# A change to a kernel

A Trainium2 kernel in raw Bass. Each change is traced through the code before it is run; then its result is given, and at the end why.

## The inputs

The reference program's inputs, by name, type and shape:

~~~text
x: float32 [12500, 64]
src: int32 [212500]
dst: int32 [212500]
edge_attr_64: float32 [212500, 64]
L0_gnn_W: float32 [64, 128]
L0_gnn_attn_l: float32 [2, 64]
L0_gnn_attn_r: float32 [2, 64]
L0_gnn_bn_gamma: float32 [64]
L0_gnn_bn_beta: float32 [64]
L1_gnn_W1: float32 [64, 64]
L1_gnn_a1s: float32 [64]
L1_gnn_a1d: float32 [64]
L1_gnn_b1: float32 [64]
L1_gnn_W2: float32 [64, 64]
L1_gnn_a2s: float32 [64]
L1_gnn_a2d: float32 [64]
L1_gnn_b2: float32 [64]
L1_gnn_W3: float32 [64, 64]
L1_gnn_a3s: float32 [64]
L1_gnn_a3d: float32 [64]
L1_gnn_b3: float32 [64]
~~~

## The kernel

This version passes the check below. Parts that the changes do not touch are left out, as marked.

~~~python
from contextlib import ExitStack
import concourse.bass as bass
from concourse import mybir
F32 = mybir.dt.float32
I32 = mybir.dt.int32
BF16 = mybir.dt.bfloat16
ALU = mybir.AluOpType
ACT = mybir.ActivationFunctionType
AX = mybir.AxisListType
P = 128
D = 64
ROWS = 125
NB = P
CUTS = 5
Q = 16
CAP = P * Q
GROUP = 4
BANK = 512
CHUNKS = -(-Q // GROUP)
RING = 4
SLOPE = 0.2
EPS = 1e-5
BIG = float(2 ** 80)
ROW = D + 3
INTS = 4
FLOATS = 2
def bcast(ap, axis, count):
    wide = ap.unsqueeze(axis)
    shape = list(wide.shape)
    shape[axis] = count
    return wide.to_broadcast(shape)
def chunk_cols(g):
    return range(g * GROUP, min((g + 1) * GROUP, Q))
class Constants:
    def __init__(self, nc, ctx):
        def sb(name, shape, dt=F32):
            return ctx.enter_context(nc.sbuf_tensor(name, shape, dt))
        self.ident = sb("ident", [P, P])
        self.ones = sb("ones", [P, P])
        self.iota_nodes = sb("iota_nodes", [P, NB])
        self.lag = sb("lag", [P, P])
# ... lines 42 to 47 stand in the diff
    def sem(self, name):
        self.taken.append(self.nc.alloc_semaphore(name=name))
        return self.taken[-1]
# ... lines 51 to 54 left out
def wait_apart(eng, sem, value, passed):
    eng.wait_ge(sem, value)
    eng.sem_inc(passed, 1)
def own_steps(eng, chain, base=0):
    count = {}
    def step(ins, signal=None):
        signal, before = (chain, base) if signal is None else (signal, 0)
        count[id(signal)] = count.get(id(signal), 0) + 1
        ins.then_inc(signal, 1)
        eng.wait_ge(signal, before + count[id(signal)])
    step.taken = lambda: count[id(chain)]
    return step
def list_units(nc, con, dst, unit_ints, unit_floats, n_nodes, n_edges, make_nodes):
# ... lines 68 to 72 left out
    SUMS = 5
    assert rows * row_len == n_edges and dst.shape[0] >= groups * CAP
    assert SUMS * (per_part + 1) <= BANK and blocks <= groups <= P and groups < 256
    with ExitStack() as ctx:
        def sb(name, shape, dt=F32):
            return ctx.enter_context(nc.sbuf_tensor(name, shape, dt))
# ... lines 79 to 117 left out
        sem = con.sem
        dst_loaded, stored = sem("dst_loaded"), sem("list_stored")
# ... lines 120 to 125 left out
        with nc.Block() as block:
# ... lines 127 to 260 left out
            def _(te):
# ... lines 262 to 269 left out
                for c in range(per_part + 1):
                    ins = te.matmul(ps_sums[:, SUMS * c:SUMS * (c + 1)],
# ... lines 272 to 279 left out
        self.ve, self.n, self.step = ve, nodes, own_steps(ve, nodes.chain)
# ... lines 281 to 284 left out
        ve, n = self.ve, self.n
# ... lines 286 to 292 left out
        ve, n = self.ve, self.n
# ... lines 294 to 297 left out
        ve, n = self.ve, self.n
# ... lines 299 to 303 left out
class FirstNodes:
    def __init__(self, nc, con, ctx, x, x_nodes, attn_l, attn_r, w, table, heads):
        def sb(name, shape, dt=F32):
            return ctx.enter_context(nc.sbuf_tensor(name, shape, dt))
        def ps(name):
            return ctx.enter_context(nc.psum_tensor(name, [P, BANK], F32))
        sem = con.sem
        self.con, self.x, self.attn, self.w, self.table, self.heads = con, x, (attn_l, attn_r), w, table, heads
# ... lines 312 to 318 left out
        self.small = [sb(f"n0_small{k}", [ROWS, nb])[:, :] for k in range(3)]
# ... lines 320 to 329 left out
        self.turned, self.turned_copied, self.multiplied, self.products_copied, self.stored = (
            sem("n0_turned"), sem("n0_turned_copied"), sem("n0_multiplied"), sem("n0_products_copied"),
            sem("n0_stored"))
# ... lines 333 to 357 left out
        step = own_steps(ve, self.w_made)
# ... lines 359 to 407 left out
    def tensor(self, te, first, last):
        if first == 0:
            te.wait_ge(self.w_made, 5)
        for g in range(first, last):
            if g < self.groups:
# ... lines 413 to 416 left out
                for j in range(GROUP // 2):
                    b = g * GROUP + 2 * j
                    ins = te.transpose(self.ps_t[g % 2][:, j * ROWS:(j + 1) * ROWS],
# ... lines 420 to 422 left out
            if g >= 1:
# ... lines 424 to 426 left out
                for j in range(GROUP // 2):
                    at = 2 * j * self.width
                    ins = te.matmul(self.ps_o[(g - 1) % 2][0:ROWS, at:at + 2 * self.width],
# ... lines 430 to 443 left out
class MiddleNodes:
    def __init__(self, nc, con, ctx, x, gamma, beta, w, a_src, a_dst):
        def sb(name, shape, dt=F32):
            return ctx.enter_context(nc.sbuf_tensor(name, shape, dt))
        self.nc, self.con, self.x = nc, con, x
# ... lines 449 to 468 left out
    def run(self, h_rows, x_rows, table):
        nc, con, nb, chunks, groups = self.nc, self.con, self.nb, self.chunks, self.groups
# ... lines 471 to 482 left out
        with ExitStack() as ctx:
            def sb(name, shape, dt=F32):
                return ctx.enter_context(nc.sbuf_tensor(name, shape, dt))
# ... lines 486 to 505 left out
            turned, turned_copied, multiplied, products_scaled, stored = (
                sem("n1_turned"), sem("n1_turned_copied"), sem("n1_multiplied"), sem("n1_products_scaled"),
                sem("n1_stored"))
            with nc.Block() as block:
# ... lines 510 to 579 left out
                def _(ac):
# ... lines 581 to 593 left out
                    def scale_products(g):
# ... lines 595 to 597 left out
                        for j in range(GROUP):
                            b = g * GROUP + j
                            ins = ac.activation(rows_out[:, b, 1:ROW], ps_o[g % 2][0:ROWS, j * width:(j + 1) * width],
# ... lines 601 to 621 left out
                def _(te):
# ... lines 623 to 625 left out
                    for c in range(chunks):
                        te.wait_ge(h_loaded[c], 16)
                        for cols in wide(self.cols(c).start, self.cols(c).stop):
                            ins = sum_blocks(ps_mean, hs, cols, cols.start == 0, cols.stop == nb)
                    ins.then_inc(summed, 1)
                    for c in range(chunks):
                        te.wait_ge(squared, c + 1)
                        for cols in wide(self.cols(c).start, self.cols(c).stop):
                            ins = sum_blocks(ps_var, sq, cols, cols.start == 0, cols.stop == nb)
                    ins.then_inc(var_summed, 1)
                    te.wait_ge(w_made, 7)
                    for g in range(groups + 1):
                        if g < groups:
# ... lines 639 to 642 left out
                            for j in range(GROUP // 2):
                                b = g * GROUP + 2 * j
                                ins = te.transpose(ps_t[g % 2][:, j * ROWS:(j + 1) * ROWS],
                                                   hs[:, b:b + 2, :].rearrange("p t d -> p (t d)"),
                                                   con.ident[0:ROWS, 0:ROWS])
                            ins.then_inc(turned, 1)
                        if g >= 1:
# ... lines 650 to 652 left out
                            for j in range(GROUP // 2):
                                at = 2 * j * width
                                ins = te.matmul(ps_o[(g - 1) % 2][0:ROWS, at:at + 2 * width],
                                                h_t[(g - 1) % 2][:, j * ROWS:(j + 1) * ROWS], pair_w[:, :])
                            ins.then_inc(multiplied, 1)
def heads_layer(nc, con, name, units, src, dst, table, out, middle, edge_attr, attn_l, w_out):
# ... lines 659 to 663 left out
    PARTS = 3
    PAIRS = Q // 2
    TURN_BANKS = 2
    IN_PSUM = GROUP
    HALVED = (Q - IN_PSUM) // 3
    IOTA_AT = P
    assert HALVED == IN_PSUM
    RESULT_AT, PROJ_AT, CARRY_AT = heads * part, heads * part + NB, heads * part + NB + D
    MAX_AT = BANK // 2
    MAX_IN_AT = Q * PARTS * vals
    assert CARRY_AT + heads * part <= BANK and MAX_IN_AT + heads <= MAX_AT
    with ExitStack() as ctx:
        def sb(tag, shape, dt=F32):
            return ctx.enter_context(nc.sbuf_tensor(f"{name}_{tag}", shape, dt))
        def ps(tag):
            return ctx.enter_context(nc.psum_tensor(f"{name}_{tag}", [P, BANK], F32))
        def sem(tag):
            return con.sem(f"{name}_{tag}")
# ... lines 682 to 685 left out
        def before(h, by=1):
# ... lines 687 to 690 left out
        idx = ring(sb, "idx", [P, Q], I32)
        dst_ids = ring(sb, "dst_ids", [P, Q], I32)
        rows_in = ring(sb, "rows_in", [P, Q, row])
# ... lines 694 to 699 left out
        mask = sb("mask", [P, Q, NB], BF16)
# ... lines 701 to 735 left out
        int_loaded, idx_loaded, meta_loaded, own_loaded, gathered, stored, edges_loaded = (
            ring(sem, tag) for tag in ("int_loaded", "idx_loaded", "meta_loaded", "own_loaded",
                                      "gathered", "stored", "edges_loaded"))
# ... lines 739 to 744 stand in the diff
        local_made, onehot_built, turned, onehot_copied, mask_made, unit_used = (
            sem("local_made"), sem("onehot_built"), sem("turned"), sem("onehot_copied"), sem("mask_made"),
            sem("unit_used"))
        pairs_turned, pairs_copied, scored, scores_copied, scores_ready = (
            sem("pairs_turned"), sem("pairs_copied"), sem("scored"), sem("scores_copied"), sem("scores_ready"))
        masked_made, columns_maxed, maxima_turned = (
            sem("masked_made"), sem("columns_maxed"), sem("maxima_turned"))
        split_made, expanded, logits_made, weights_made, rescaled = (
            sem("split_made"), sem("expanded"), sem("logits_made"), sem("weights_made"), sem("rescaled"))
# ... lines 754 to 756 left out
        def last_round(eng):
            last = eng.value_load(con.last_unit[0:1, 0:1], min_val=0, max_val=unit_ints.shape[0] - 2 * RING)
            return eng.snap(last // RING)
        def unit_rounds(eng):
            return eng.snap(last_round(eng) + 1)
        with nc.Block() as block:
            @block.sync
            def _(sp):
                def node0_of(ints):
                    return sp.value_load(ints[0:1, 0:1], min_val=0, max_val=table.shape[0] - NB)
                def load_window(tile, array, edge0, loaded):
                    window = array[bass.ds(edge0, CAP)]
                    if len(array.shape) == 1:
                        sp.dma_start(tile[:, :], window.rearrange("(p t) -> p t", p=P)).then_inc(loaded, 16)
                    else:
                        sp.dma_start(tile[:, :, :], window.rearrange("(p t) d -> p t d", p=P)).then_inc(loaded, 16)
                def wait_used(sem, value, wait):
                    if wait:
                        wait_apart(sp, sem, value, passed_sp)
                def load_unit(u, h, k, wait):
                    wait_used(gathered[h], 16 * Q * k, wait)
                    load_int(u, h)
                    wait_apart(sp, int_loaded[h], 16 * k + 16, passed_sp)
                    node0 = node0_of(unit_int[h])
                    edge0 = sp.value_load(unit_int[h][0:1, 1:2], min_val=0, max_val=src.shape[0] - CAP)
                    load_edges(u, h, k, wait, node0, edge0)
                def load_int(u, h):
                    sp.dma_start(unit_int[h][:, :], unit_ints[bass.ds(u, 1), :]).then_inc(int_loaded[h], 16)
                def load_edges(u, h, k, wait, node0, edge0):
                    load_window(idx[h], src, edge0, idx_loaded[h])
                    wait_used(local_made, RING * k + h + 1 - RING, wait)
                    load_window(dst_ids[h], dst, edge0, meta_loaded[h])
                    sp.dma_start(unit_par[h][:, :], unit_floats[bass.ds(u, 1), :].to_broadcast([P, FLOATS])
                                 ).then_inc(meta_loaded[h], 16)
                    wait_used(unit_used, RING * k + h + 1 - RING, wait)
                    sp.dma_start(own[h][:, :], table[bass.ds(node0, NB), :]).then_inc(own_loaded[h], 16)
                    wait_used(rows_weighted, RING * k + h + 2 - RING, wait or h == RING - 1)
# ... lines 794 to 797 left out
                def store(u, h, k):
# ... lines 799 to 801 left out
                    wait_apart(sp, stored[before(h)], 16 * k + 32 + 16 * (h > 0), passed_sp)
                    wait_apart(sp, out_made, u + 4, passed_sp)
                    sp.dma_start(out[bass.ds(node0, NB), :], out_sb[h][:, :]).then_inc(stored[h], 16)
                for h in range(RING):
                    sp.sem_inc(stored[h], 32)
# ... lines 807 to 810 left out
                rounds = sp.snap(last + 1)
# ... lines 812 to 814 left out
                                 ).then_inc(w_loaded, 16)
                sp.dma_start(al[:, :], attn_l.rearrange("h d -> (h d)").partition_broadcast(P)
                             ).then_inc(w_loaded, 16)
# ... lines 818 to 823 stand in the diff
                        store(h - 2, h - 2, 0)
                with sp.Fori(0, last) as i:
                    for h in range(RING):
                        n = sp.snap(RING * i + RING + h)
                        load_unit(n + RING, h, i + 2, True)
                        store(sp.snap(RING * i + RING - 2 + h), before(h, 2), sp.snap(i + 1) if h >= 2 else i)
# ... lines 830 to 835 stand in the diff
                    wait_apart(sp, own_loaded[h], 16 * rounds + 16, passed_sp)
                    if h == 0:
                        wait_apart(sp, store_int_loaded[0], 32 * rounds + 16, passed_sp)
                    wait_apart(sp, edges_loaded[h], 16 * rounds + 16, passed_sp)
                    wait_apart(sp, stored[h], 16 * rounds + 32, passed_sp)
            @block.gpsimd
            def _(gp):
                rounds = unit_rounds(gp)
                def gather(h, t):
                    gp.indirect_dma_start(rows_in[h][:, t, :], None, table[:, :],
                                          bass.IndirectOffsetOnAxis(ap=idx[h][:, t:t + 1], axis=0)
                                          ).then_inc(gathered[h], 16)
                with gp.Fori(0, rounds) as i:
                    for h in range(RING):
                        gp.wait_ge(rows_taken[h], i + 1)
                        wait_apart(gp, idx_loaded[h], 16 * i + 16, passed_gp)
# ... lines 852 to 854 left out
            def _(ve):
                rounds = unit_rounds(ve)
                STEPS = 24
                for h in range(RING):
                    ve.sem_inc(rows_taken[h], 1)
# ... lines 860 to 870 left out
                def localize(k, h):
                    ve.wait_ge(meta_loaded[h], 32 * k + 32)
# ... lines 873 to 875 left out
                    ve.tensor_scalar(dst_local[:, :], dst_ids[h][:, :], unit_par[h][:, 0:1], None,
                                     ALU.subtract).then_inc(local_made, 1)
# ... lines 878 to 881 left out
                def take_rows(i, h, n):
                    ve.wait_ge(gathered[h], 16 * Q * i + 16 * Q)
# ... lines 884 to 889 left out
                def begin(i, h, step):
                    ve.wait_ge(own_loaded[h], 16 * i + 16)
                    step(ve.tensor_copy(node_vals[:, 0:heads], own[h][:, D + heads:row]))
                    ve.sem_inc(unit_used, 1)
                def head_max(n, hd, step):
# ... lines 895 to 902 left out
                    ve.sem_inc(columns_maxed, 1)
                def finish(n, step):
# ... lines 905 to 910 left out
                    ve.tensor_scalar(result[:, D:2 * D], acc[:, part:part + D], inverse[:, 1:2], None,
                                     ALU.mult).then_inc(result_made, 1)
# ... lines 913 to 981 left out
            def _(ac):
# ... lines 983 to 989 left out
                def copy_pairs(n):
                    ac.wait_ge(pairs_turned, n + 1)
                    for j0 in range(0, PAIRS, GROUP):
                        j1 = min(j0 + GROUP, PAIRS)
                        ins = ac.activation(
# ... lines 995 to 1027 left out
                def make_masked(n, hd):
                    for t in range(Q):
                        tile = ps_masked[hd][:, t, :] if t < IN_PSUM else masked[:, hd, t - IN_PSUM, :]
                        ins = ac.activation(tile, mask[:, t, :], ACT.Identity, bias=scores_sum[:, t, hd:hd + 1])
# ... lines 1032 to 1037 left out
                with ac.Fori(0, rounds) as i:
                    for h in range(RING):
# ... lines 1040 to 1054 left out
                        ac.activation(weights, logits[:, :, :], ACT.Exp).then_inc(weights_made, 1)
                        ac.activation(rescale[h][:, :], rescale[h][:, :], ACT.Exp).then_inc(rescaled, 1)
# ... lines 1057 to 1063 left out
            def _(te):
                rounds = unit_rounds(te)
                def turn_pairs(n, k, h):
# ... lines 1067 to 1069 left out
                    for j in range(PAIRS):
                        ins = te.transpose(ps_turn[j // GROUP][:, j % GROUP * P:(j % GROUP + 1) * P],
                                           edges[h][:, 2 * j:2 * j + 2, :].rearrange("p t d -> p (t d)"),
                                           con.ident[:, :])
                    ins.then_inc(pairs_turned, 1)
                def score_pairs(n):
# ... lines 1076 to 1078 left out
                    for j in range(PAIRS):
                        at = 2 * heads * j
                        ins = te.matmul(ps_scores[:, at:at + 2 * heads], pairs_t[:, j, :], pair_w[:, :])
                    ins.then_inc(scored, 1)
                def turn_onehot(n, h, chunks):
                    te.wait_ge(onehot_built, n + 1)
                    te.wait_ge(pairs_copied, n + 1)
                    for g in chunks:
                        if g >= TURN_BANKS:
                            te.wait_ge(onehot_copied, CHUNKS * n + g - TURN_BANKS + 1)
                        for t in chunk_cols(g):
                            ins = te.transpose(ps_turn[g % TURN_BANKS][0:NB, t % GROUP * P:(t % GROUP + 1) * P],
                                               onehot[h][:, t, :], con.ident[:, :])
                        ins.then_inc(turned, 1)
                def turn_result(n, h):
                    te.wait_ge(out_made, n + 1)
                    wait_apart(te, result_made, n + 1, passed_te)
                    te.matmul(carry_ps, shift_mat[before(h)][:, :], acc[:, :])
                    te.transpose(result_ps, result[:, :], con.ident[0:NB, 0:NB]).then_inc(result_turned, 1)
                def project(n):
                    te.wait_ge(result_copied, n + 1)
                    te.matmul(proj_ps, result_t[:, :], w_heads[:, :]).then_inc(projected, 1)
                def aggregate(n, h):
                    te.wait_ge(out_made, n + 2)
                    te.wait_ge(rows_weighted, n + 1)
                    for t in range(Q):
                        ins = te.matmul(acc_ps, onehot[h][:, t, :], weighted[:, t, :], start=t == 0, stop=t == Q - 1)
                    ins.then_inc(aggregated, 1)
                te.sem_inc(aggregated, 2)
# ... lines 1108 to 1113 left out
                with te.Fori(0, rounds) as i:
                    for h in range(RING):
# ... lines 1116 to 1120 left out
                        for hd in range(heads):
                            ins = te.transpose(ps_edge[0:NB, MAX_AT + hd * P:MAX_AT + (hd + 1) * P],
                                               column_max[:, hd, :], con.ident[:, :])
                        ins.then_inc(maxima_turned, 1)
                        turn_result(n, h)
                        te.wait_ge(split_made, n + 1)
                        for t in range(Q):
                            te.matmul(ps_edge[:, PARTS * vals * t:PARTS * vals * (t + 1)],
# ... lines 1129 to 1132 left out
                        project(n)
                        turn_pairs(n + 2, i + (h >= 2), before(h, 2))
                        aggregate(n, before(h))
                n = te.snap(RING * rounds)
                turn_result(n, 0)
                project(n)
                aggregate(n, RING - 1)
                turn_result(te.snap(n + 1), 1)
                project(te.snap(n + 1))
def plain_layer(nc, con, name, units, src, dst, table, out, bias, residual=None, last_rows=None, next_weights=None):
    unit_ints, unit_floats = units
    part = D + 1
    src_at, dst_at = part, part + 1
# ... lines 1146 to 1151 stand in the diff
    IOTA_AT, MROW_AT, MAX_AT, MAX_IN_AT = 0, P, 2 * P, 3 * P
    PROJ_AT, CARRY_AT = P, P
    with ExitStack() as ctx:
        def sb(tag, shape, dt=F32):
            return ctx.enter_context(nc.sbuf_tensor(f"{name}_{tag}", shape, dt))
        def ps(tag, banks=1):
            return ctx.enter_context(nc.psum_tensor(f"{name}_{tag}", [P, banks * BANK], F32))
        def sem(tag):
            return con.sem(f"{name}_{tag}")
# ... lines 1161 to 1166 left out
        def before(h, by=1):
            return (h - by) % RING
        unit_int = ring(sb, "unit_int", [1, INTS], I32)
        store_int = [sb(f"store_int{k}", [1, INTS], I32) for k in range(2)]
        unit_par = ring(sb, "unit_par", [P, FLOATS])
        idx = ring(sb, "idx", [P, Q], I32)
        dst_ids = ring(sb, "dst_ids", [P, Q], I32)
        rows_all = sb("rows_in", [P, RING, Q, ROW])
        rows_in = [rows_all[:, k, :, :] for k in range(RING)]
# ... lines 1176 to 1179 left out
        mask = two(sb, "mask", [P, Q, NB])
        score_sb = sb("score_sb", [P, THIRD, NB])
        small = sb("small", [P, Q - THIRD, NB])
        prob = two(sb, "prob", [P, Q, NB])
# ... lines 1184 to 1202 left out
        ps_score = ps("ps_score", -(-(Q - THIRD) * NB // BANK))
        ps_max, ps_er, ps_sums, ps_out = ps("ps_max"), ps("ps_er"), two(ps, "ps_sums"), ps("ps_out")
        score_ps = ps_score[:, 0:(Q - THIRD) * NB].rearrange("p (t n) -> p t n", n=NB)
        iota, max_row = (ps_max[:, at:at + NB] for at in (IOTA_AT, MROW_AT))
        maxima = ps_max[0:NB, MAX_AT:MAX_AT + P]
        er_row = ps_er[:, 0:NB]
        carried_max = ps_max[0:NB, MAX_IN_AT:MAX_IN_AT + 1]
# ... lines 1210 to 1230 stand in the diff
            last = eng.value_load(con.last_unit[0:1, 0:1], min_val=0, max_val=unit_ints.shape[0] - 2 * RING)
            return eng.snap(last // RING)
        def unit_rounds(eng):
            return eng.snap(last_round(eng) + 1)
        with nc.Block() as block:
            @block.sync
            def _(sp):
                def node0_of(ints):
                    return sp.value_load(ints[0:1, 0:1], min_val=0, max_val=table.shape[0] - NB)
                def load_window(tile, array, edge0, loaded):
                    sp.dma_start(tile[:, :], array[bass.ds(edge0, CAP)].rearrange("(p t) -> p t", p=P)
                                 ).then_inc(loaded, 16)
                def wait_used(sem, value, wait):
# ... lines 1244 to 1250 stand in the diff
                    edge0 = sp.value_load(unit_int[h][0:1, 1:2], min_val=0, max_val=src.shape[0] - CAP)
                    load_edges(u, h, k, wait, node0, edge0)
# ... lines 1253 to 1259 stand in the diff
                    sp.dma_start(unit_par[h][:, :], unit_floats[bass.ds(u, 1), :].to_broadcast([P, FLOATS])
                                 ).then_inc(meta_loaded[h], 16)
                    sp.dma_start(own[h][:, :], table[bass.ds(node0, NB), :]).then_inc(own_loaded[h], 16)
                def load_residual(n, h):
                    if residual is not None:
                        node0 = node0_of(unit_int[h])
                        if not isinstance(n, int) or n >= 2:
                            wait_apart(sp, out_made, n, passed_sp)
                        sp.dma_start(res_sb[h][:, :], residual[bass.ds(node0, NB), :]
                                     ).then_inc(res_loaded[h], 16)
# ... lines 1270 to 1272 left out
                def store(u, h, k):
# ... lines 1274 to 1280 left out
                        last0 = sp.value_load(store_int[h % 2][0:1, 3:4], min_val=0, max_val=2 * NB)
                    wait_apart(sp, stored[before(h)], k16 * k + 2 * k16 + k16 * (h > 0), passed_sp)
                    wait_apart(sp, out_made, u + OFF, passed_sp)
# ... lines 1284 to 1289 stand in the diff
                last = last_round(sp)
                rounds = sp.snap(last + 1)
                sp.dma_start(bias_sb[:, :], bias.partition_broadcast(NB)).then_inc(w_loaded, 16)
                if next_weights:
                    load_extended(sp, ext, *next_weights, w_loaded)
                for h in range(RING):
                    sp.sem_inc(stored[h], 32 * STORES)
                for h in range(RING - 2, RING):
                    sp.sem_inc(res_loaded[h], 16)
                for h in range(1, RING):
                    load_unit(h, h, 0, False)
                sp.wait_ge(int_loaded[0], 16)
# ... lines 1302 to 1306 left out
                with sp.Fori(0, last) as i:
                    for h in range(RING):
# ... lines 1309 to 1311 left out
                        store(sp.snap(RING * i + RING - 2 + h), before(h, 2), sp.snap(i + 1) if h >= 2 else i)
                for h in range(2, RING):
                    store(sp.snap(RING * last + h), h, last)
                for h in range(RING):
                    wait_apart(sp, idx_loaded[h], 16 * rounds + 16, passed_sp)
                    wait_apart(sp, meta_loaded[h], 32 * rounds + 32, passed_sp)
                    wait_apart(sp, own_loaded[h], 16 * rounds + 16, passed_sp)
                    if h == 0:
                        wait_apart(sp, store_int_loaded[0], 32 * rounds + 16, passed_sp)
                    wait_apart(sp, stored[h], 16 * STORES * rounds + 32 * STORES, passed_sp)
                if residual is not None:
                    sp.dma_start(out[N_OUT - NB:N_OUT, :], last_rows[NB:2 * NB, :]).then_inc(last_stored, 16)
                    sp.wait_ge(last_stored, 16)
            @block.gpsimd
            def _(gp):
                rounds = unit_rounds(gp)
# ... lines 1328 to 1336 stand in the diff
                        gp.wait_ge(aggregated, n + OFF - RING + 1)
                        wait_apart(gp, idx_loaded[h], 16 * i + 16, passed_gp)
                        for t in range(Q):
                            gather(h, t)
            @block.vector
# ... lines 1342 to 1347 stand in the diff
                step = own_steps(ve, state_set)
                step(ve.memset(acc_in[:, :], 0.0))
# ... lines 1350 to 1354 left out
                step(ve.memset(prob[1][:, :, :], 0.0))
                step(ve.memset(sums[0], 0.0))
                step(ve.tensor_copy(iota, con.iota_nodes[:, :]))
                if residual is not None:
                    step(ve.memset(res_sb[RING - 2][:, :], 0.0))
                    step(ve.memset(res_sb[RING - 1][:, :], 0.0))
                    ve.sem_inc(out_made, 1)
# ... lines 1362 to 1364 left out
                def localize(k, h):
                    ve.wait_ge(meta_loaded[h], 32 * k + 32)
                    ve.tensor_scalar(dst_local[:, :], dst_ids[h][:, :], unit_par[h][:, 0:1], None,
                                     ALU.subtract).then_inc(local_made, 1)
# ... lines 1369 to 1375 left out
                def finish(i, h, n, step):
# ... lines 1377 to 1385 left out
                    ve.scalar_tensor_tensor(result[:, :], acc[:, 1:part], inverse[:, 0:1], bias_sb[:, :],
                                            ALU.mult, ALU.add).then_inc(result_made, 1)
                    if residual is not None:
                        ve.wait_ge(result_made, n + 1)
                        ve.wait_ge(res_loaded[k], 16 * i + 16)
                        ve.wait_ge(stored[k], 16 * STORES * (i + 1 + (h >= 2)))
                        ve.tensor_tensor(out_sb[k][:, :], result[:, :], res_sb[k][:, :], ALU.add
                                         ).then_inc(out_made, 1)
                def begin_sums(h, n, step):
                    row = self_row[(h - 1) % 2]
                    ve.wait_ge(acc_turned, n + 1)
                    step(ve.tensor_tensor(acc_in[:, :], row[:, :], carried[h % 2], ALU.add))
                def make_shift(k, h):
                    ve.wait_ge(meta_loaded[h], 32 * k + 32)
                    ve.tensor_scalar(shift_mat[h % 2][:, :], con.lag[:, :], unit_par[h][0:NB, 1:2], None, ALU.is_equal)
                def begin(i, h, step):
# ... lines 1402 to 1404 left out
                    ve.wait_ge(own_loaded[h], 16 * i + 16)
                    step(ve.tensor_tensor(self_max[:, :], own[h][:, src_at:src_at + 1], own[h][:, dst_at:dst_at + 1],
                                          ALU.add))
                    step(ve.scalar_tensor_tensor(self_max[:, :], self_max[:, :], SLOPE, self_max[:, :],
                                                 ALU.mult, ALU.max))
                    step(ve.scalar_tensor_tensor(max_before[:, :], self_max[:, :], fresh[:, 0:1], carried_max,
                                                 ALU.mult, ALU.add))
# ... lines 1412 to 1431 stand in the diff
                    step(ve.tensor_reduce(max_unit[:, :], maxima, AX.X, ALU.max))
                    step(ve.scalar_tensor_tensor(max_unit[:, :], max_unit[:, :], SLOPE, max_unit[:, :],
# ... lines 1434 to 1445 stand in the diff
                with ve.Fori(0, rounds) as i:
                    for h in range(RING):
                        n = ve.snap(RING * i + h)
                        step = own_steps(ve, chain, ve.snap(n * STEPS))
# ... lines 1450 to 1455 left out
                n = ve.snap(RING * rounds)
                step = own_steps(ve, chain, ve.snap(n * STEPS))
                finish(rounds, 0, n, step)
                begin_sums(0, n, step)
                finish(rounds, 1, ve.snap(n + 1), step)
            @block.scalar
            def _(ac):
                rounds = unit_rounds(ac)
                def widen_er(n, k, h):
                    ac.wait_ge(own_loaded[h], 16 * k + 16)
                    if not isinstance(n, int):
# ... lines 1467 to 1473 left out
                def copy_out(i, h, n):
                    if residual is None:
                        k = before(h, 2)
                        ac.wait_ge(projected, n + 1)
# ... lines 1478 to 1507 stand in the diff
                    n = ac.snap(RING * rounds + h)
                    copy_result(n)
                    copy_out(rounds, h, n)
            @block.tensor
            def _(te):
                rounds = unit_rounds(te)
                def turn_er(n):
                    te.wait_ge(er_made, n + 1)
                    if not isinstance(n, int):
                        te.wait_ge(mask_made, n)
                    te.transpose(er_row, er_wide[:, :], con.ident[0:NB, 0:NB]).then_inc(er_turned, 1)
                def project(n):
                    if residual is None:
                        te.wait_ge(result_copied, n + 1)
                        te.matmul(ps_proj, result_t[:, :], ext[0][:, :]
                                  ).then_inc(projected, 1)
                def turn_result(n):
                    if residual is None:
                        te.wait_ge(out_made, n + 1)
                        wait_apart(te, result_made, n + 1, passed_te)
                        te.transpose(ps_result, result[:, :], con.ident[0:NB, 0:NB]).then_inc(result_turned, 1)
# ... lines 1529 to 1539 stand in the diff
                te.wait_ge(rows_set, 1)
                te.wait_ge(state_set, 13 if next_weights else 11)
                if next_weights:
                    te.wait_ge(w_made, 4)
                turn_er(0)
                with te.Fori(0, te.snap(RING // 2 * rounds)) as i:
                    for h in range(2):
# ... lines 1547 to 1571 stand in the diff
    groups = -(-n_edges // CAP)
    grid = -(-(blocks * groups + 2 * RING) // P) * P
    rows = n_nodes + NB
    def dram(name, shape, dt=F32):
        return nc.dram_tensor(name, shape, dt).ap()
    unit_ints, unit_floats = dram("unit_ints", (grid, INTS), I32), dram("unit_floats", (grid, FLOATS))
# ... lines 1578 to 1581 left out
    with ExitStack() as ctx:
        con = Constants(nc, ctx)
        con.pads = [t[n_nodes:rows, :] for t in [h_in, x_mid] + tables]
# ... lines 1585 to 1592 left out
        for k, (bias, following) in enumerate(plain):
            con.end_phase()
            plain_layer(nc, con, f"plain{k}", units, src, dst, tables[k], tables[k + 1] if following else out,
                        bias, residual=None if following else x_mid, last_rows=last_rows,
# ... lines 1597 to 1616 left out
~~~

## The check

Each version is built for the chip and then run in the instruction-level simulator with its race detector on. The run must end, and the outputs must be finite and agree with the reference within bounds. A version can fail by a data race, a semaphore race, a deadlock, NaN or inf, wrong values, a read of memory that it has not written, or a refusal by the build. The simulator fills memory that was never written with NaN and refuses most reads of bytes that still belong to an earlier tile. The race detector takes semaphore waits and drains, with what follows from them, as order. Queue order serves between TensorE's matmuls and transposes, except in the row-tile case below; on another engine it does not order a compute instruction's write after an earlier compute instruction's read, whatever the distance. It also counts as data races, when nothing orders them, two engines on one PSUM bank and 32-partition quadrant, reads included; two matmuls from different row tiles of one tiling mode into one bank and quadrant; and two Pool instructions in which different Q7 cores both read or both write the same 16 partitions, the cores being counted from each operand's start partition. A wait on an engine's compute instruction covers its earlier compute instructions. Most reads of SBUF or PSUM bytes last written under another tensor's name are refused, padding included.

## Change 1, to the kernel above

~~~diff
--- before.py
+++ after.py
@@ -42,6 +42,7 @@
         self.node_id = sb("node_id", [P, 1])
         self.eps = sb("eps", [P, 1])
         self.last_unit = sb("last_unit", [1, 1], I32)
+        self.first_idx = sb("first_idx", [P, Q], I32)
         self.nc = nc
         self.taken = []
         self.pads = []
@@ -739,6 +740,7 @@
         rows_taken = ring(sem, "rows_taken")
         store_int_loaded = [sem(f"store_int_loaded{k}") for k in range(2)]
         w_loaded, w_made, state_set = sem("w_loaded"), sem("w_made"), sem("state_set")
+        first_loaded = sem("first_loaded")
         middle_loaded = sem("middle_loaded")
         chain = sem("chain")
         passed_sp, passed_gp, passed_te = sem("passed_sp"), sem("passed_gp"), sem("passed_te")
@@ -818,6 +820,7 @@
                 for h in range(1, RING):
                     load_unit(h, h, 0, False)
                 middle_count = middle.load(sp, middle_loaded)
+                load_window(con.first_idx, src, 0, first_loaded)
                 for h in range(RING):
                     load_unit(RING + h, h, 1, True)
                     if h >= 2:
@@ -830,6 +833,7 @@
                 for h in range(2, RING):
                     store(sp.snap(RING * last + h), h, last)
                 sp.wait_ge(middle_loaded, middle_count)
+                sp.wait_ge(first_loaded, 16)
                 for h in range(RING):
                     wait_apart(sp, idx_loaded[h], 16 * rounds + 16, passed_sp)
                     wait_apart(sp, meta_loaded[h], 32 * rounds + 32, passed_sp)
@@ -1146,6 +1150,8 @@
     out_cols = D if residual is not None else ROW
     OFF = RING
     HALF, REST = Q // 2, 12
+    EARLY = REST
+    PARTS = slice(0, GROUP), slice(GROUP, HALF), slice(HALF, Q)
     THIRD = Q // 4
     STORES = 2 if residual is not None else 1
     N_OUT = out.shape[0]
@@ -1210,21 +1216,22 @@
         sums = [t[0:NB, 0:part] for t in ps_sums]
         carried = [t[0:NB, CARRY_AT:CARRY_AT + part] for t in ps_sums]
         ps_result, ps_proj = ps_out[0:D, 0:NB], ps_out[0:NB, PROJ_AT:PROJ_AT + ROW - 1]
-        int_loaded, idx_loaded, meta_loaded, own_loaded, gathered, stored, res_loaded = (
+        int_loaded, idx_loaded, meta_loaded, own_loaded, gathered, gathered_last, stored, res_loaded = (
             ring(sem, tag) for tag in ("int_loaded", "idx_loaded", "meta_loaded", "own_loaded",
-                                      "gathered", "stored", "res_loaded"))
+                                      "gathered", "gathered_last", "stored", "res_loaded"))
         store_int_loaded = [sem(f"store_int_loaded{k}") for k in range(2)]
         w_loaded, w_made, state_set = sem("w_loaded"), sem("w_made"), sem("state_set")
         chain = sem("chain")
         passed_sp, passed_gp, passed_te = sem("passed_sp"), sem("passed_gp"), sem("passed_te")
         local_made, mask_made, unit_used = sem("local_made"), sem("mask_made"), sem("unit_used")
         er_made, er_turned = sem("er_made"), sem("er_turned")
-        scored, tops_made, shrunk, scores_taken = sem("scored"), sem("tops_made"), sem("shrunk"), sem("scores_taken")
+        scored_early, scored, tops_made, shrunk, scores_taken = (
+            sem("scored_early"), sem("scored"), sem("tops_made"), sem("shrunk"), sem("scores_taken"))
         columns_maxed, maxima_turned = sem("columns_maxed"), sem("maxima_turned")
         max_made, max_turned = sem("max_made"), sem("max_turned")
         logits_made, weights_made, rescaled = sem("logits_made"), sem("weights_made"), sem("rescaled")
         aggregated, acc_turned, acc_carried = sem("aggregated"), sem("acc_turned"), sem("acc_carried")
-        last_stored, rows_set = sem("last_stored"), sem("rows_set")
+        last_stored, rows_set, first_copied = sem("last_stored"), sem("rows_set"), sem("first_copied")
         result_made, result_turned, result_copied, projected, out_made = (
             sem("result_made"), sem("result_turned"), sem("result_copied"), sem("projected"), sem("out_made"))
         def last_round(eng):
@@ -1244,7 +1251,8 @@
                     if wait:
                         wait_apart(sp, sem, value, passed_sp)
                 def load_unit(u, h, k, wait):
-                    wait_used(gathered[h], 16 * Q * k, wait)
+                    wait_used(gathered[h], 16 * EARLY * k, wait)
+                    wait_used(gathered_last[h], 16 * (Q - EARLY) * k, wait)
                     load_int(u, h)
                     wait_apart(sp, int_loaded[h], 16 * k + 16, passed_sp)
                     node0 = node0_of(unit_int[h])
@@ -1253,7 +1261,8 @@
                 def load_int(u, h):
                     sp.dma_start(unit_int[h][:, :], unit_ints[bass.ds(u, 1), :]).then_inc(int_loaded[h], 16)
                 def load_edges(u, h, k, wait, node0, edge0):
-                    load_window(idx[h], src, edge0, idx_loaded[h])
+                    if not isinstance(u, int) or u > 0:
+                        load_window(idx[h], src, edge0, idx_loaded[h])
                     wait_used(local_made, RING * k + h + 1 - RING, wait)
                     load_window(dst_ids[h], dst, edge0, meta_loaded[h])
                     wait_used(unit_used, RING * k + h + 1 - RING, wait)
@@ -1284,6 +1293,7 @@
                     sp.dma_start(out[bass.ds(node0, NB), :], out_sb[h][:, :]).then_inc(stored[h], 16)
                     if residual is not None:
                         sp.dma_start(last_rows[bass.ds(last0, NB), :], out_sb[h][:, :]).then_inc(stored[h], 16)
+                sp.sem_inc(idx_loaded[0], 16)
                 load_edges(0, 0, 0, False, 0, 0)
                 load_int(0, 0)
                 load_store_int(0, 0)
@@ -1328,9 +1338,8 @@
                 def gather(h, t):
                     gp.indirect_dma_start(rows_in[h][:, t, :], None, table[:, :],
                                           bass.IndirectOffsetOnAxis(ap=idx[h][:, t:t + 1], axis=0)
-                                          ).then_inc(gathered[h], 16)
-                gp.memset(rows_in[RING - 1][:, :, :], 0.0).then_inc(rows_set, 1)
-                gp.wait_ge(rows_set, 1)
+                                          ).then_inc(gathered[h] if t < EARLY else gathered_last[h], 16)
+                gp.wait_ge(first_copied, 1)
                 with gp.Fori(0, rounds) as i:
                     for h in range(RING):
                         n = gp.snap(RING * i + h)
@@ -1342,6 +1351,8 @@
             def _(ve):
                 rounds = unit_rounds(ve)
                 STEPS = 17
+                ve.tensor_copy(idx[0][:, :], con.first_idx[:, :]).then_inc(first_copied, 1)
+                ve.memset(rows_in[RING - 1][:, :, :], 0.0).then_inc(rows_set, 1)
                 ve.wait_ge(w_loaded, 4 * 16 if next_weights else 16)
                 if next_weights:
                     make_extended(ve, own_steps(ve, w_made), ext)
@@ -1412,20 +1423,19 @@
                     step(ve.tensor_scalar(row[:, :], own[h][:, 0:part], fresh[:, 0:1], None, ALU.mult))
                     ve.sem_inc(unit_used, 1)
                 def weigh(i, n, h, step):
-                    ve.wait_ge(scored, n + 1)
+                    tile = prob[h % 2]
+                    ve.wait_ge(scored_early, n + 1)
                     step(ve.tensor_tensor(top[:, :, :], score_sb[:, :, :], score_ps[:, 0:THIRD, :], ALU.max))
                     step(ve.tensor_tensor(top[:, :, :], top[:, :, :], score_ps[:, THIRD:2 * THIRD, :], ALU.max))
+                    step(ve.scalar_tensor_tensor(tile[:, 0:THIRD, :], score_sb[:, :, :], SLOPE, score_sb[:, :, :],
+                                                 ALU.mult, ALU.max))
+                    ve.wait_ge(scored, n + 1)
                     ve.tensor_tensor(top[:, :, :], top[:, :, :], score_ps[:, 2 * THIRD:3 * THIRD, :], ALU.max
                                      ).then_inc(tops_made, 1)
                     ve.wait_ge(tops_made, n + 1)
                     step(ve.tensor_tensor(top[:, 0:2, :], top[:, 0:2, :], top[:, 2:4, :], ALU.max))
                     ve.tensor_tensor(column_max[:, :], top[:, 0, :], top[:, 1, :], ALU.max
                                      ).then_inc(columns_maxed, 1)
-                    tile = prob[h % 2]
-                    step(ve.scalar_tensor_tensor(tile[:, 0:THIRD, :], score_sb[:, :, :], SLOPE, score_sb[:, :, :],
-                                                 ALU.mult, ALU.max))
-                    ve.wait_ge(shrunk, n + 1)
-                    ve.tensor_tensor(tile[:, THIRD:Q, :], small[:, :, :], score_ps, ALU.max).then_inc(scores_taken, 1)
                     begin_sums(h, n, step)
                     make_shift(i + (h == RING - 1), after(h))
                     ve.wait_ge(maxima_turned, n + 1)
@@ -1434,12 +1444,16 @@
                                                  ALU.mult, ALU.max))
                     ve.tensor_tensor(max_wide[:, :], max_before[:, :].to_broadcast([NB, P]),
                                      max_unit[:, :].to_broadcast([NB, P]), ALU.max).then_inc(max_made, 1)
+                    ve.wait_ge(shrunk, n + 1)
+                    ve.tensor_tensor(tile[:, THIRD:Q, :], small[:, :, :], score_ps, ALU.max).then_inc(scores_taken, 1)
                     ve.wait_ge(max_made, n + 1)
                     step(ve.tensor_tensor(rescale[h][:, :], max_before[:, :], max_wide[:, 0:1], ALU.subtract))
                     ve.wait_ge(max_turned, n + 1)
                     ve.wait_ge(scores_taken, n + 2)
-                    ve.tensor_tensor(tile[:, :, :], tile[:, :, :], bcast(max_row, 1, Q), ALU.subtract
-                                     ).then_inc(logits_made, 1)
+                    for cols in PARTS:
+                        count = cols.stop - cols.start
+                        ve.tensor_tensor(tile[:, cols, :], tile[:, cols, :], bcast(max_row, 1, count), ALU.subtract
+                                         ).then_inc(logits_made, 1)
                 localize(0, 0)
                 make_shift(0, 0)
                 build_mask(0, 0, step)
@@ -1478,30 +1492,36 @@
                         ac.wait_ge(stored[k], 16 * i + 16 + 16 * (h >= 2))
                         ac.activation(out_sb[k][:, 1:ROW], ps_proj, ACT.Copy
                                       ).then_inc(out_made, 1)
+                def score(h, tiles):
+                    for t in tiles:
+                        ins = ac.activation(score_sb[:, t, :] if t < THIRD else score_ps[:, t - THIRD, :],
+                                            mask[h % 2][:, t, :], ACT.Identity,
+                                            bias=rows_in[h][:, t, src_at:src_at + 1])
+                    return ins
                 if residual is None:
                     ac.sem_inc(out_made, 1)
                     ac.wait_ge(state_set, 13)
                 ac.sem_inc(rescaled, 2)
-                ac.sem_inc(weights_made, 1)
+                ac.sem_inc(weights_made, len(PARTS))
                 ac.sem_inc(scores_taken, 1)
                 widen_er(0, 0, 0)
                 with ac.Fori(0, rounds) as i:
                     for h in range(RING):
                         n = ac.snap(RING * i + h)
                         widen_er(n + 1, i + (h == RING - 1), after(h))
-                        ac.wait_ge(gathered[h], 16 * Q * i + 16 * Q)
                         ac.wait_ge(mask_made, n + 1)
                         ac.wait_ge(scores_taken, n + 1)
-                        for t in range(Q):
-                            ins = ac.activation(score_sb[:, t, :] if t < THIRD else score_ps[:, t - THIRD, :],
-                                                mask[h % 2][:, t, :], ACT.Identity,
-                                                bias=rows_in[h][:, t, src_at:src_at + 1])
-                        ins.then_inc(scored, 1)
+                        ac.wait_ge(gathered[h], 16 * EARLY * i + 16 * EARLY)
+                        score(h, range(0, EARLY)).then_inc(scored_early, 1)
+                        ac.wait_ge(gathered_last[h], 16 * (Q - EARLY) * i + 16 * (Q - EARLY))
+                        score(h, range(EARLY, Q)).then_inc(scored, 1)
                         ac.wait_ge(tops_made, n + 1)
                         ac.activation(small[:, :, :], score_ps, ACT.Copy, scale=SLOPE).then_inc(shrunk, 1)
                         copy_result(n)
-                        ac.wait_ge(logits_made, n + 1)
-                        ac.activation(prob[h % 2][:, :, :], prob[h % 2][:, :, :], ACT.Exp).then_inc(weights_made, 1)
+                        for k, cols in enumerate(PARTS):
+                            ac.wait_ge(logits_made, len(PARTS) * n + k + 1)
+                            ac.activation(prob[h % 2][:, cols, :], prob[h % 2][:, cols, :], ACT.Exp
+                                          ).then_inc(weights_made, 1)
                         ac.activation(rescale[h][:, :], rescale[h][:, :], ACT.Exp).then_inc(rescaled, 1)
                         copy_out(i, h, n)
                 for h in range(2):
@@ -1529,11 +1549,14 @@
                 def turn_sums(n, h):
                     wait_apart(te, result_made, n + 1, passed_te)
                     te.matmul(carried[h % 2], shift_mat[(h - 1) % 2][:, :], acc[:, :]).then_inc(acc_turned, 1)
-                def aggregate(slot, h, cols):
-                    for t in cols:
+                def aggregate(n, slot, h, tiles):
+                    for t in tiles:
+                        for k, cols in enumerate(PARTS):
+                            if t == cols.start:
+                                te.wait_ge(weights_made, len(PARTS) * n + k + 1)
                         rows = rows_all[:, bass.ds(slot, 1), t, 0:part].rearrange("p s d -> p (s d)")
                         ins = te.matmul(sums[h % 2], prob[h % 2][:, t, :], rows, start=t == 0, stop=t == Q - 1)
-                    if Q - 1 in cols:
+                    if Q - 1 in tiles:
                         ins.then_inc(aggregated, 1)
                 te.sem_inc(aggregated, OFF - 1)
                 te.sem_inc(result_turned, 1)
@@ -1547,25 +1570,25 @@
                         n = te.snap(2 * i + h)
                         slot = te.snap((n + RING - 1) % RING)
                         turn_er(n + 1)
-                        te.wait_ge(weights_made, n + 1)
-                        aggregate(slot, h - 1, range(0, HALF))
+                        aggregate(n, slot, h - 1, range(0, HALF))
                         turn_sums(n, h)
                         turn_result(n)
                         te.wait_ge(columns_maxed, n + 1)
                         te.transpose(maxima, column_max[:, :], con.ident[:, :]).then_inc(maxima_turned, 1)
-                        aggregate(slot, h - 1, range(HALF, REST))
+                        aggregate(n, slot, h - 1, range(HALF, REST))
                         te.wait_ge(max_made, n + 1)
                         te.matmul(carried_max, shift_mat[(h + 1) % 2][:, :], max_wide[:, 0:1])
                         te.transpose(max_row, max_wide[:, :], con.ident[0:NB, 0:NB]).then_inc(max_turned, 1)
                         project(n)
-                        aggregate(slot, h - 1, range(REST, Q))
+                        aggregate(n, slot, h - 1, range(REST, Q))
                 n = te.snap(RING * rounds)
                 turn_sums(n, 0)
-                te.wait_ge(weights_made, n + 1)
-                aggregate(RING - 1, 1, range(Q))
-                for k in range(2):
-                    turn_result(te.snap(n + k))
-                    project(te.snap(n + k))
+                turn_result(n)
+                aggregate(n, RING - 1, 1, range(0, HALF))
+                project(n)
+                aggregate(n, RING - 1, 1, range(HALF, Q))
+                turn_result(te.snap(n + 1))
+                project(te.snap(n + 1))
 def graph_network(nc, n_nodes, n_edges, x, src, dst, edge_attr, w0, attn_l, attn_r, gamma, beta, w1, a1s,
                   a1d, b1, w2, a2s, a2d, b2, w3, a3s, a3d, b3, out):
     blocks = -(-n_nodes // NB)
~~~

### Trace

1. The diff in order.
 - `Constants` gains `first_idx` [P, 16] int32, 64 bytes a partition.
 - `heads_layer` gains `first_loaded`, a DMA of `src[0:CAP]` into it, and a final wait.
 - `plain_layer` gains `EARLY` = 12, `PARTS` = (0,4),(4,8),(8,16), the ring `gathered_last`, `scored_early` and `first_copied`.
 - `load_unit` waits on two gather semaphores; `load_edges` skips `idx[0]` for unit 0; sp adds 16 to `idx_loaded[0]`.
 - gpsimd splits the gather semaphore, drops its memset and waits on `first_copied`; VectorE copies `idx[0]` and clears `rows_in[3]`.
 - `weigh` is reordered and makes logits in three parts; ScalarE scores in two parts and does Exp in three.
 - TensorE's `aggregate` waits per part, and its tail is reordered.

2. Who writes `con.first_idx` before VectorE reads it? `load_window(con.first_idx, src, 0, first_loaded)` writes it under that name, and `sp.wait_ge(first_loaded, 16)` stands before the heads block ends. The plain phases follow `con.end_phase()`. Unit 0 used edge0 = 0 before too: `load_edges(0, 0, 0, False, 0, 0)`. The copy is int32 to int32, and the Trainium skill's VectorE page calls that exact below 2^24, above any row index here unless the table were huge. The operand is legal.

3. Is `idx[0]` ordered between copy, gathers and reload? The copy increments `first_copied`; gpsimd waits for 1, then gathers. The reload for u = 4 waits `gathered[0]` >= 16*12 = 192 and `gathered_last[0]` >= 16*4 = 64, so all sixteen gathers have read their columns. Units 1 to 3 have int u > 0 and still load. The chain is complete.

4. Can `idx_loaded[0]` be met by the wrong increment? `sp.sem_inc(idx_loaded[0], 16)` gives 16; gpsimd at i = 0 waits 16. The next 16 come from the u = 4 DMA, issued only after the gathers behind that wait. At i = 1 the wait is 32. At the end, 16 plus `rounds` loads equals `16 * rounds + 16`. Each value has one source.

5. Gather counts. At i = 0 ScalarE waits 192 and 64; at i = 1, 384 and 128. Could unit n+4 add to `gathered[h]` before the wait for unit n? Its gather needs `aggregated` >= n+5, which with the preset 3 means TensorE trip n+1, which aggregates unit n after its Exp on ScalarE, after both waits. The counter waits only on full sums of 12 or 4 DMAs, so partial increments from several DMAs cannot satisfy it.

6. Is the moved memset of `rows_in[3]` safe? VectorE increments `rows_set`; TensorE waits `rows_set` before trip 0, where slot = (0+3)%4 = 3 is read. The gather into slot 3 at n = 3 needs `aggregated` >= 4, which is preset 3 plus trip 0. So memset, read and overwrite are in order. Slots 0 to 2 are filled by gathers before use. Removing gpsimd's own wait leaves no other user.

7. PSUM banks during early scores. `score_ps` has 12*128 = 1536 floats, three banks. Tiles 0..3 are in `score_sb`, 4..7 in bank 0, 8..11 in bank 1, 12..15 in bank 2. `scored_early` follows tile 11. VectorE then reads `score_ps[:, 0:4]` (bank 0) and `[4:8]` (bank 1) while ScalarE writes bank 2. Bank 2 is read only after `ve.wait_ge(scored, n + 1)`. The split falls exactly on a bank edge, so no collision. ScalarE's bias reads for t < 12 are disjoint from the gathers still landing in t >= 12.

8. ScalarE's `small` pass reads all three banks after `tops_made`. Does VectorE touch them before `shrunk`? Between lie folds of `top`, `begin_sums` (ps_sums), `make_shift`, the reduce of `maxima` (ps_max) and `max_wide`. None is a score bank. The later max reads them after `ve.wait_ge(shrunk, n + 1)`. ScalarE's next writes wait `scores_taken` >= n+2 for unit n+1, which that max produces. `small` and `score_sb` are guarded by the same wait.

9. The write of `tile[:, 0:THIRD]` is now earlier. Might TensorE still read `prob[h % 2]` for unit n-2? `begin_sums` inside `weigh` waits `acc_turned` n+1, which needs `result_made` n+1 from `finish(n)`; hence `finish(n)` is issued before `weigh(n)`. Its wait on `aggregated` is in left-out lines. The old write also stood before `begin_sums`, and `scored_early` follows every ScalarE wait that `scored` did except those on the gathers, and the gathers cover only unit n-4. Nothing that could order this write was removed.

10. VectorE same-engine hazards. `top` is read by the `column_max` instruction without its own wait, but the `begin_sums` step is waited and covers it before the next unit. `tile[:, 4:16]` is written with `scores_taken`, and `ve.wait_ge(scores_taken, n + 2)` precedes the logits. `tile[:, 0:4]` is a waited step. The number of chain steps in `weigh` is eight before and after, so `STEPS` = 17 stays.

11. Part counts. Logits give 3n+1, 3n+2, 3n+3 for unit n; ScalarE waits `3 * n + k + 1`. Weights are preset 3; unit n-1 part k ends at 3+3(n-1)+k+1 = 3n+k+1, which TensorE waits at t = 0, 4, 8. Trip 0 is met by the preset, with `prob[1]` zeroed. Trip 5 waits 16, 17, 18: unit 4's parts. Ranges 0:8, 8:12 and 12:16 meet the starts 0, 4 and 8 once each. The `rescale` Exp comes after all three logits waits, so its VectorE write is covered.

12. Aggregation now starts after part 0. Could VectorE still be reading that bank? Trip n writes `sums[(n-1)%2]`; the VectorE reads there are `finish(n-1)` and `begin_sums(n-1)`, the latter a waited step before the logits of n-1. VectorE is then reading `max_row` in ps_max. TensorE's next ps_max write waits `columns_maxed` n+1, issued after all three logits instructions. `carried_max` waits `max_made`, after which VectorE touches no ps_max until `max_turned`. Banks stay apart.

13. Is there a cycle? Trip n: weights parts 0 and 1 of n-1, then `turn_sums` on `finish(n)`, then `columns_maxed`, which needs ScalarE's scores only. ScalarE's `shrunk` precedes `copy_result`, so VectorE's later wait is met. `max_made` comes before that wait, so TensorE can turn the maximum. `project` waits `copy_result(n)`, whose `turn_result(n)` is already issued. Part 2 weights of n-1 depend on nothing in TensorE's trip n.

14. Tail, n = 4*rounds. `turn_sums` and `turn_result(n)` need `finish(n)`, fed by trip n-1. `aggregate(0:8)` goes to `sums[1]`; `project(n)` goes to ps_out in another bank, so the accumulation group is untouched. ScalarE's tail `copy_result(n)` needs only the turn. Then 8:16 lets `finish(n+1)` run; `turn_result(n+1)` waits `out_made` n+2 from `copy_out(n)`, fed by `project(n)`. With a residual both helpers do nothing. It ends.

15. Weighing. Every new access found has a printed ordering line. Six more semaphores and 64 bytes are small, though the totals cannot be formed. The riskiest access is the VectorE read of `score_ps` banks 0 and 1 during ScalarE's writes; it is closed by `EARLY = REST` (12), a bank edge, and the wait on `scored`. The remaining doubt sits in the left-out `finish` waits. The forecast is a pass.

Verdict before the run: it passes the check (chance of passing: 87 in 100).

### Result

The version passed the check. It also gave the right result on a Trainium2 chip.

## Why change 1 passed

A near version failed with a data race:

~~~text
RaceCondition: Single-core race (core 0)
WRITE(plain0_shift_mat1) without proper synchronization with prior op READ(plain0_shift_mat1) which is PE instruction #7667, but this WRITE is only synchronized with PE instructions through #7658.
Prior Instruction I-6087 :  PE Matmult out=[dt.float32@plain0_ps_sums0_set+128:[[512, 128], [1, 65]]] in=[dt.float32@plain0_acc_set:[[65, 128], [1, 65]], dt.float32@plain0_shift_mat1_set:[[128, 128], [1, 128]]] start_tensor_calc=True stop_tensor_calc=True tile_size=(128, 128) tile_position=(0, 0)  update:S[plain0_acc_turned]++1
[cut]
~~~

From that version to this one:

~~~diff
--- before.py
+++ after.py
@@ -1437,4 +1437,5 @@
                     ve.tensor_tensor(column_max[:, :], top[:, 0, :], top[:, 1, :], ALU.max
                                      ).then_inc(columns_maxed, 1)
+                    begin_sums(h, n, step)
                     make_shift(i + (h == RING - 1), after(h))
                     ve.wait_ge(maxima_turned, n + 1)
@@ -1444,5 +1445,4 @@
                     ve.tensor_tensor(max_wide[:, :], max_before[:, :].to_broadcast([NB, P]),
                                      max_unit[:, :].to_broadcast([NB, P]), ALU.max).then_inc(max_made, 1)
-                    begin_sums(h, n, step)
                     ve.wait_ge(shrunk, n + 1)
                     ve.tensor_tensor(tile[:, THIRD:Q, :], small[:, :, :], score_ps, ALU.max).then_inc(scores_taken, 1)
~~~

The easiest place to break is the shift matrix. In trip n, `turn_sums` reads `shift_mat[(h - 1) % 2]`, and `make_shift(i + (h == RING - 1), after(h))` overwrites `shift_mat[(h + 1) % 2]`, the same buffer. The write is safe because `begin_sums(h, n, step)` stands just before it. That call executes `ve.wait_ge(acc_turned, n + 1)`, and the `turn_sums` matmul is what increments `acc_turned`. The change moves the work around this pair but keeps the pair in order.

The near version called `begin_sums` only after the `max_made` increment, so `make_shift` came first. Its message names PE matmult I-6087, which writes `plain0_ps_sums0` at +128, reads `plain0_shift_mat1` and updates `plain0_acc_turned`. That is `turn_sums` with h even. The racing write to `plain0_shift_mat1` was synchronized with PE only through #7658, while the read is #7667. The only writer in the printed loop is `make_shift`.

The rule comes from the message and the check: a write on another engine needs a wait covering the earlier read. The new early read of `score_ps` also holds. Tiles 4 to 11 fill two whole banks before `scored_early`, and the last bank is read only after `scored`.

The trace in hindsight. The forecast was right. Steps 7 and 8 settled the PSUM overlap of the early scores, and steps 3 to 6 settled the gather counts; their numbers recount correctly. The trace did not close the shift matrix risk: step 8 lists `make_shift` only to say it is no score bank, and no step pairs its write with the `turn_sums` read.

One count is false. Step 15 says "Six more semaphores"; the diff adds six in `plain_layer` (four `gathered_last`, `scored_early`, `first_copied`) and `first_loaded` in `heads_layer`, seven in all.

Step 9 rested on `finish` waits that are left out. The result settles that doubt and the space totals.

To carry over. When waits and calls are reordered on one engine, find for each overwritten buffer the other engine's last read, and check that the wait covering it still stands before the write, even when that wait is hidden in a helper called for something else.
